# A change to a kernel

A Trainium2 kernel in raw Bass. Each change is traced through the code before it is run; then its result is given, and at the end why.

## The inputs

From the reference program:

~~~python
kernel_name = 'mk_decoder_postln_d2_seqx_r4_151b4e'
~~~

The reference program's inputs, by name, type and shape:

~~~text
x: float32 [16, 128, 512]
ctx_2048: float32 [16, 128, 512]
L0_attn_wq_down: float32 [512, 192]
L0_attn_q_norm_w: float32 [192]
L0_attn_wq_up: float32 [192, 2048]
L0_attn_wq_rope: float32 [192, 1024]
L0_attn_wkv_down: float32 [512, 128]
L0_attn_kv_norm_w: float32 [128]
L0_attn_wkv_up: float32 [128, 4096]
L0_attn_wk_rope: float32 [512, 64]
L0_attn_wo: float32 [2048, 512]
L0_xattn_W_q: float32 [128, 512]
L0_xattn_W_kv: float32 [128, 1024]
L0_xattn_W_out: float32 [512, 128]
L0_xattn_b_out: float32 [128]
L0_ffn_in_gamma: float32 [512]
L0_ffn_in_beta: float32 [512]
L0_ffn_agg_w: float32 [512, 512]
L0_ffn_agg_b: float32 [512]
L0_ffn_pn_gamma: float32 [512]
L0_ffn_pn_beta: float32 [512]
L0_ffn_d1_w: float32 [512, 2048]
L0_ffn_d1_b: float32 [2048]
L0_ffn_d2_w: float32 [2048, 512]
L0_ffn_d2_b: float32 [512]
L0_ffn_bc_w: float32 [512, 512]
L0_ffn_bc_b: float32 [512]
L0_ffn_gate_w: float32 [512, 512]
L0_ffn_gate_b: float32 [512]
L0_ffn_out_gamma: float32 [512]
L0_ffn_out_beta: float32 [512]
L1_attn_Wq: float32 [512, 512]
L1_attn_bq: float32 [512]
L1_attn_Wk: float32 [512, 512]
L1_attn_bk: float32 [512]
L1_attn_Wv: float32 [512, 512]
L1_attn_bv: float32 [512]
L1_attn_Wo: float32 [512, 512]
L1_attn_bo: float32 [512]
L1_xattn_w: float32 [512]
L1_xattn_u: float32 [512]
L1_ffn_w1: float32 [2048, 512]
L1_ffn_w2: float32 [512, 2048]
~~~

## The kernel

This version passes the check below. Parts that the changes do not touch are left out, as marked.

~~~python
from contextlib import ExitStack
import concourse.bass as bass
from concourse import mybir
F32 = mybir.dt.float32
F32R = mybir.dt.float32r
BF16 = mybir.dt.bfloat16
ACT = mybir.ActivationFunctionType
ALU = mybir.AluOpType
X = mybir.AxisListType.X
B, T, D = 16, 128, 512
NC = D // 128
H0, QR, KVR, DN, DR = 16, 192, 128, 128, 64
# ... lines 13 to 17 left out
    def __init__(self, ctx, nc, name, uses, shared=None):
# ... lines 19 to 22 left out
        self.before = {}
# ... lines 24 to 27 left out
        self.after = {u: self.before[u] + parts for u, parts in uses}
# ... lines 29 to 35 left out
class Steps:
    def __init__(self, ctx, nc, name, steps):
        self.sem = ctx.enter_context(nc.semaphore(name))
        self.steps = steps.split()
        self.n = len(self.steps)
        self.given = 0
    def did(self, step):
        assert self.steps[self.given % self.n] == step, (step, self.steps[self.given % self.n])
        self.given += 1
        return self.sem, 1
    def at(self, b, step):
        return b * self.n + self.steps.index(step) + 1
# ... lines 48 to 50 left out
def wait_apart(eng, sem, value, tick):
    eng.wait_ge(sem, value)
    eng.sem_inc(tick, 1)
def reciprocal_deviation(pool, moments, at, steps, b, var, rstd, power, eps, tick, one="eps", two="rstd"):
    wait_apart(pool, moments, at, tick)
# ... lines 56 to 58 left out
def layer0_attention(nc, dram):
    with ExitStack() as ctx:
        def sb(name, shape, dt=F32):
            return ctx.enter_context(nc.sbuf_tensor(name, shape, dt))
        def sem(name):
            return ctx.enter_context(nc.semaphore(name))
# ... lines 65 to 182 left out
        at = Bank(ctx, nc, "at", [("x", 1), ("c", 4), ("p0", 1), ("p1", 1), ("p2", 1), ("p3", 1), ("k0", 1), ("k1", 1)])
# ... lines 184 to 195 left out
        rms_ready = Steps(ctx, nc, "rms_steps", "eps rstd")
# ... lines 197 to 202 left out
        n1_rstd = Steps(ctx, nc, "norm1_rstd_steps", "eps rstd")
# ... lines 204 to 215 left out
        n2_rstd = Steps(ctx, nc, "norm2_rstd_steps", "eps rstd")
# ... lines 217 to 557 left out
        def _(dve):
            for bank in banks:
                dve.engine_nop().then_inc(bank.drained, START)
            def attn(b, s):
# ... lines 562 to 596 left out
                if s - 2 in SC:
                    g = SC.index(s - 2)
                    dve.wait_ge(a_exp, b * 4 + g + 1)
                    dve.reciprocal(ainv[:, g, :], asum[:, g, :]).then_inc(a_inv, 1)
# ... lines 601 to 620 left out
            def inverse(b, t):
                bank = xs[t % 2]
                dve.wait_ge(bank.drained, bank.read(b, f"s{t}"))
                dve.reciprocal(xinv[:, t % 4:t % 4 + 1], xsum[:, t % 4:t % 4 + 1]).then_inc(x_inv, 1)
# ... lines 625 to 753 left out
def thought(nc, dram, W, ident, identb, tick, tick2, second_in):
    with ExitStack() as ctx:
        def sb(name, shape, dt=F32):
            return ctx.enter_context(nc.sbuf_tensor(name, shape, dt))
# ... lines 758 to 785 left out
        with ExitStack() as c:
            act_s = Steps(c, nc, "first_scalar", "tT")
            dve_s = Steps(c, nc, "first_vector", "stats moments normed scaled t th")
            pool_s = Steps(c, nc, "first_gpsimd", "power ones eps rstd")
            pe_s = Steps(c, nc, "first_tensor", "t agg")
# ... lines 791 to 805 left out
            def _(pool):
                pool.memset(power[:], -0.5).then_inc(*pool_s.did("power"))
                pool.memset(ones[:], 1.0).then_inc(*pool_s.did("ones"))
                pool.wait_ge(dve_s.sem, dve_s.at(0, "moments"))
# ... lines 810 to 813 left out
            def _(dve):
                dve.wait_ge(weights_in, 64)
                dve.bn_stats(st[:, 0:6], th[:]).then_inc(*dve_s.did("stats"))
                dve.wait_ge(dve_s.sem, dve_s.at(0, "stats"))
                dve.bn_aggr(st[:, 6:8], st[:, 0:6]).then_inc(*dve_s.did("moments"))
# ... lines 819 to 843 left out
        with ExitStack() as c:
            act_s = Steps(c, nc, "steps_scalar", "g0 g1 w1b g2 w2b g3")
            dve_s = Steps(c, nc, "steps_vector", "stats moments normed scaled t biased "
                          "sum1 mean1 inv1 a10 a11 a12 a13 shift1 diag1 sum2 mean2 inv2 a2 shift2 diag2")
            pool_s = Steps(c, nc, "steps_gpsimd", "eps rstd")
# ... lines 849 to 871 left out
            def _(pool):
                with pool.Fori(0, K_STEPS) as k:
                    reciprocal_deviation(pool, dve_s.sem, dve_s.at(k, "moments"), pool_s, k, st[:, 7:8], rs[:],
                                         power[:], 1e-6, tick)
            @block.vector
            def _(dve):
# ... lines 878 to 887 left out
                with dve.Fori(0, K_STEPS) as k:
                    dve.wait_ge(dy.drained, k * 1 + START)
                    dve.bn_stats(st[:, 0:6], th[:]).then_inc(*dve_s.did("stats"))
                    wait_apart(dve, dve_s.sem, dve_s.at(k, "stats"), tick2)
                    dve.bn_aggr(st[:, 6:8], st[:, 0:6]).then_inc(*dve_s.did("moments"))
# ... lines 893 to 906 left out
                    dve.reciprocal(winv[:], wscale[:]).then_inc(*dve_s.did("inv1"))
                    dve.wait_ge(dve_s.sem, dve_s.at(k, "inv1"))
# ... lines 909 to 925 left out
                    dve.reciprocal(winv[:, 0:1], wscale[:, 0:1]).then_inc(*dve_s.did("inv2"))
# ... lines 927 to 1033 left out
        with ExitStack() as c:
            steps = Steps(c, nc, "last_steps", "turned tT bc summed halved")
# ... lines 1036 to 1061 left out
                dve.wait_ge(steps.sem, steps.at(0, "bc"))
                dve.tensor_tensor(t[:], ps[0:B, :], small["bcb"][:], ALU.add).then_inc(*order["summed"])
                dve.wait_ge(steps.sem, steps.at(0, "summed"))
                dve.tensor_scalar(t[:], t[:], 0.5, None, ALU.mult).then_inc(*order["halved"])
H1, D1 = 16, 32
def second_layer(nc, dram, W, ident, identb, tick, tick2, second_in):
    with ExitStack() as ctx:
        def sb(name, shape, dt=F32):
            return ctx.enter_context(nc.sbuf_tensor(name, shape, dt))
        def sem(name):
            return ctx.enter_context(nc.semaphore(name))
        gate, wq, wk, wv = (W[n] for n in ("gate", "wq1", "wk1", "wv1"))
        wo = sb("wo1", [128, NC, D])
        rows = {n: sb(n, [128, D]) for n in ("gb", "og", "ob", "bo")}
        cols = {n: sb(n, [128, 4]) for n in ("bq", "bk", "bv", "wu", "ww")}
        causal = sb("causal2", [128, 128])
        power = sb("power2", [128, 1])
        wreset = sb("wreset", [128, NC, T])
        reset = sb("reset", [128, NC, T])
        x2 = sb("x2t", [128, D])
        hb = sb("hbt", [128, D])
        xT = sb("xTt", [128, NC, 128])
        tg = sb("tg", [128, D])
        r3 = sb("r3", [128, D])
        st = sb("st3", [128, 8])
        rs = sb("rs3", [128, 1])
        st4 = sb("st4", [128, 8])
        rs4 = sb("rs4", [128, 1])
        x3b = sb("x3b", [128, D])
        r4 = sb("r4", [128, D])
        x3T = sb("x3Tt", [128, NC, 128])
        qT = sb("qT1", [128, 4, 128])
        kT = sb("kT1", [128, 4, 128])
        v = sb("v1", [128, D])
        p = sb("p1", [128, 4, D])
        pT = sb("pT1", [128, 4, D])
        pmax = sb("pmax", [128, 4, 4])
        psum = sb("psum", [128, 4, 4])
        pinv = sb("pinv", [128, 4, 4])
        oT = sb("oT1", [128, 4, 128])
        x4 = sb("x4", [128, D])
        x4r = sb("x4r", [128, D])
        cx = sb("cx", [128, D])
        kk = sb("kk", [128, D])
        vv = sb("vv", [128, D])
        uk = sb("uk", [128, D])
        on = sb("on", [128, D + 1])
        pn = sb("pn", [128, D + 1])
        qn = sb("qn", [128, D + 1])
        ob_ = sb("obefore", [128, D])
        no = sb("no", [128, D])
        ae = sb("ae", [128, 2, D])
        a2 = sb("a2e2", [128, 2, D])
        r5 = sb("r5", [128, D])
        x5 = sb("x5", [128, D])
        st5 = sb("st5", [128, 8])
        rs5 = sb("rs5", [128, 1])
        sc = sb("sc", [128, 8])
        tq = sb("tq", [128, D])
        hmax = sb("hmax", [128, 4])
        xq = sb("xq", [128, D], BF16)
        xqT = sb("xqT", [128, NC, 128], BF16)
        h = sb("h1", [128, HID])
        hq = sb("hq", [128, HID], BF16)
        hqT = sb("hqT", [128, NH, 128], BF16)
        e = Bank(ctx, nc, "e", [("x2T", 1), ("gate", 1)])
        f = [Bank(ctx, nc, "f0", [("x3T", 1), ("s0", 1), ("p0", 1), ("o", 1), ("y", 1)]),
             Bank(ctx, nc, "f1", [("q", 1), ("s1", 1), ("p1", 1)]),
             Bank(ctx, nc, "f2", [("k", 1), ("s2", 1), ("p2", 1)]),
             Bank(ctx, nc, "f3", [("v", 1), ("s3", 1), ("p3", 1)])]
        kv = Bank(ctx, nc, "kv", [("kT", 1), ("vT", 1)])
        g = [Bank(ctx, nc, "g0", [("wkv", 1), ("h0", 1), ("h2", 1), ("t0", 1), ("t2", 1), ("y", 1)]),
             Bank(ctx, nc, "g1", [("xq", 1), ("h1", 1), ("h3", 1), ("t1", 1), ("t3", 1)])]
        weights_in = sem("second_weights_loaded")
        wo_in = sem("output_matrix_loaded")
        set_up = sem("recurrence_tables_made")
        x2_in, hb_in, cx_in, stored = sem("x2_loaded"), sem("half_broadcast_loaded"), sem("ctx2_loaded"), sem("out_stored")
# ... lines 1139 to 1145 stand in the diff
        A3 = Steps(ctx, nc, "stage3_scalar", "x4r expo expn")
        P3 = Steps(ctx, nc, "stage3_gpsimd", "uk before wo ev")
        D4 = Steps(ctx, nc, "stage4_vector", "stats moments x5 amax clip inv127 s127 m127 round bound "
                   "hm0 hm1 hm2 hm3 hmax hclip hinv hs127 hm127 hround0 hbound0 hround1 hbound1 scaled stats6 moments6 out")
        A4 = Steps(ctx, nc, "stage4_scalar", "xq g0 g1 g2 g3 hq0 hq1")
        P4 = Steps(ctx, nc, "stage4_gpsimd", "eps rstd eps6 rstd6")
        SLOTS = 9
        def pipeline(eng, stages):
            def iteration(i):
                for s in range(SLOTS):
                    for lead, stage in stages:
                        if not isinstance(i, int) or 0 <= i + lead < B:
                            stage(i + lead, s)
            for i in range(-4, 0):
                iteration(i)
            with eng.Fori(0, B - 4) as i:
                iteration(i)
            for i in range(B - 4, B):
                iteration(i)
        def first(b):
            return isinstance(b, int) and b == 0
        block = ctx.enter_context(nc.Block())
        def row(name, b):
            return dram[name][bass.ds(b, 1)].rearrange("o p n -> (o p) n") if not isinstance(b, int) else dram[name][b]
        @block.sync
        def _(sp):
            sp.dma_start(x2[:], dram["x2"][0]).then_inc(x2_in, 16)
            sp.dma_start(wo[:], dram["wo1"]).then_inc(wo_in, 16)
            sp.dma_start(hb[:], dram["hb"][0:1, :].to_broadcast([128, D])).then_inc(hb_in, 16)
            sp.dma_start(cx[:], dram["ctx"][0]).then_inc(cx_in, 16)
            for n, tile in rows.items():
                sp.dma_start(tile[:], dram[n].to_broadcast([128, D])).then_inc(weights_in, 16)
            for n, tile in cols.items():
                sp.dma_start(tile[:], dram[n]).then_inc(weights_in, 16)
            def next_x2(b, s):
                if s == 1 and not (isinstance(b, int) and b == B - 1):
                    sp.wait_ge(D1_.sem, D1_.at(b, "x2sum"))
                    sp.wait_ge(x2_in, b * 16 + 16)
                    sp.dma_start(x2[:], row("x2", b + 1)).then_inc(x2_in, 16)
                    sp.wait_ge(hb_in, b * 16 + 16)
                    sp.dma_start(hb[:], dram["hb"][bass.ds(b + 1, 1), :].to_broadcast([128, D])).then_inc(hb_in, 16)
            def next_ctx(b, s):
                if s == 1 and not (isinstance(b, int) and b == B - 1):
                    sp.wait_ge(kv.filled, kv.full(b, "vT"))
                    sp.wait_ge(cx_in, b * 16 + 16)
                    sp.dma_start(cx[:], row("ctx", b + 1)).then_inc(cx_in, 16)
            def store(b, s):
                if s == 8:
                    sp.wait_ge(D4.sem, D4.at(b, "out"))
                    sp.dma_start(row("out", b), r5[:]).then_inc(stored, 16)
            pipeline(sp, ((0, store), (1, next_ctx), (3, next_x2)))
            sp.wait_ge(stored, B * 16 + START)
        @block.tensor
        def _(pe):
            def turn(bank, use, b, src, to=None):
                pe.wait_ge(bank.drained, bank.empty(b, use))
                half = src.dtype == BF16
                dst = bank.t[:].bitcast(BF16) if half else bank.t[:]
                for c in range(4):
                    mm = pe.transpose(dst[:, c * 128:(c + 1) * 128], src[:, c * 128:(c + 1) * 128],
                                      identb[:] if half else ident[:])
                mm.then_inc(bank.filled, 1)
            def stage1(b, s):
                if s == 5:
                    pe.wait_ge(x2_in, b * 16 + 16)
                    turn(e, "x2T", b, x2[:])
                if s == 6:
                    pe.wait_ge(e.drained, e.read(b, "x2T"))
                    for c in range(NC):
                        mm = pe.matmul(e.t[:], xT[:, c, :], gate[:, c, :], start=(c == 0), stop=(c == NC - 1))
                    mm.then_inc(e.filled, 1)
            def stage2a(b, s):
                if s == 4:
                    pe.wait_ge(D1_.sem, D1_.at(b, "x3"))
                    turn(f[0], "x3T", b, r3[:])
                if s == 5:
                    pe.wait_ge(f[0].drained, f[0].read(b, "x3T"))
# ... lines 1223 to 1242 left out
            def stage2b(b, s):
# ... lines 1244 to 1262 left out
            def stage3(b, s):
                if s == 0:
                    pe.wait_ge(D2.sem, D2.at(b, "x4"))
                    turn(kv, "kT", b, x4[:])
# ... lines 1267 to 1269 left out
            def stage4(b, s):
# ... lines 1271 to 1276 left out
                if s in (3, 4):
                    if s == 3:
                        pe.wait_ge(g[1].drained, g[1].read(b, "xq"))
                    for n in (2 * s - 6, 2 * s - 5):
                        bank = g[n % 2]
                        pe.wait_ge(bank.drained, bank.empty(b, f"h{n}"))
                        for c in range(NC):
                            mm = pe.matmul(bank.t[:], xqT[:, c, :], W["w1q"][:, c, n * D:(n + 1) * D],
                                           start=(c == 0), stop=(c == NC - 1))
                        mm.then_inc(bank.filled, 1)
                if s == 6:
                    for n in range(4):
                        pe.wait_ge(A4.sem, A4.at(b, f"hq{n // 2}"))
                        turn(g[n % 2], f"t{n}", b, hq[:, n * D:(n + 1) * D])
                if s == 7:
                    pe.wait_ge(g[1].drained, g[1].read(b, "t3"))
                    pe.wait_ge(g[0].drained, g[0].empty(b, "y"))
                    for c in range(NH):
                        mm = pe.matmul(g[0].t[:], hqT[:, c, :], W["w2q"][:, c, :], start=(c == 0), stop=(c == NH - 1))
                    mm.then_inc(g[0].filled, 1)
            pe.wait_ge(second_in, 4 * 16)
            pipeline(pe, ((1, stage3), (2, stage2b), (3, stage2a), (4, stage1), (0, stage4)))
        @block.scalar
        def _(act):
            def drain(bank, use, b, out, **kw):
                act.wait_ge(bank.filled, bank.full(b, use))
                src = bank.t[:].bitcast(BF16)[:, 0:D] if out.dtype == BF16 else bank.t[:]
                act.activation(out, src, ACT.Copy, **kw).then_inc(bank.drained, 1)
            def flat(t):
                return t.rearrange("p c m -> p (c m)")
            def stage1(b, s):
                if s == 5:
                    drain(e, "x2T", b, flat(xT[:]))
                if s == 6:
                    act.wait_ge(e.drained, e.read(b, "gate"))
                    act.activation(tg[:], tg[:], ACT.Tanh, scale=0.5).then_inc(*A1.did("tanh"))
            def stage2a(b, s):
                if s == 4:
                    drain(f[0], "x3T", b, flat(x3T[:]))
                if s == 5:
                    drain(f[3], "v", b, v[:])
                if s == 7:
                    for j in range(4):
                        act.wait_ge(D2.sem, D2.at(b, f"max{j}"))
                        for m in range(4):
                            tile = p[:, j, m * 128:(m + 1) * 128]
                            ex = act.activation(tile, tile, ACT.Exp, bias=pmax[:, j, m:m + 1], accum_out=psum[:, j, m:m + 1])
                        ex.then_inc(*A2.did(f"exp{j}"))
            def stage2b(b, s):
                if s in (0, 1):
                    for j in (2 * s, 2 * s + 1):
                        drain(f[j], f"p{j}", b, pT[:, j, :])
            def stage3(b, s):
                if s == 0:
                    drain(kv, "kT", b, kk[:])
                if s == 1:
                    if not first(b):
                        act.wait_ge(g[0].drained, g[0].read(b - 1, "wkv"))
                    act.activation(x4r[:], x4[:], ACT.Copy).then_inc(*A3.did("x4r"))
                if s == 2:
                    act.wait_ge(D3.sem, D3.at(b, "e"))
                    act.activation(ae[:], ae[:], ACT.Exp).then_inc(*A3.did("expo"))
                    act.wait_ge(D3.sem, D3.at(b, "e2"))
                    act.activation(a2[:], a2[:], ACT.Exp).then_inc(*A3.did("expn"))
            def stage4(b, s):
                if s == 2:
                    act.wait_ge(D4.sem, D4.at(b, "bound"))
                    act.activation(xq[:], tq[:], ACT.Copy, bias=-MAGIC).then_inc(*A4.did("xq"))
                    drain(g[1], "xq", b, flat(xqT[:]))
                if s == 4:
                    for n in range(4):
                        act.wait_ge(g[n % 2].drained, g[n % 2].read(b, f"h{n}"))
                        act.activation(h[:, n * D:(n + 1) * D], h[:, n * D:(n + 1) * D], ACT.Gelu_apprx_tanh)\
                            .then_inc(*A4.did(f"g{n}"))
                if s == 6:
                    for n in range(2):
                        act.wait_ge(D4.sem, D4.at(b, f"hbound{n}"))
                        act.activation(hq[:, n * HID // 2:(n + 1) * HID // 2], h[:, n * HID // 2:(n + 1) * HID // 2], ACT.Copy,
# ... lines 1355 to 1361 stand in the diff
            pool.memset(power[:], -0.5).then_inc(*cst.did("power"))
            pool.memset(causal[:], 0.0).then_inc(*cst.did("causal"))
            pool.memset(reset[:], 0.0).then_inc(*cst.did("reset"))
            pool.memset(on[:, 0:1], 0.0).then_inc(*cst.did("w"))
            pool.memset(pn[:, 0:1], 0.0)
            pool.memset(qn[:, 0:1], 0.0).then_inc(*cst.did("z"))
            pool.wait_ge(cst.sem, cst.at(0, "z"))
            pool.affine_select(out=causal[:], in_=causal[:], compare_op=ALU.is_ge, fill=MASKED, base=0,
                               pattern=[[-1, 128]], channel_multiplier=1).then_inc(*cst.did("mask"))
            pool.memset(reset[:, :, 0:1], NEVER).then_inc(*cst.did("r"))
            pool.wait_ge(weights_in, 9 * 16)
            pool.wait_ge(cst.sem, cst.at(0, "r"))
            pool.tensor_tensor(wreset[:], reset[:], cols["ww"][:].rearrange("p (c o) -> p c o", o=1)
                               .to_broadcast([128, NC, T]), ALU.add).then_inc(*cst.did("resets"))
            pool.wait_ge(cst.sem, cst.at(0, "resets"))
            pool.sem_inc(set_up, 1)
            def stage1(b, s):
                if s == 7:
                    reciprocal_deviation(pool, D1_.sem, D1_.at(b, "moments"), P1, b, st[:, 7:8], rs[:], power[:], 1e-6,
                                         tick, "epsf", "rstdf")
                if s == 8:
                    pool.wait_ge(D1_.sem, D1_.at(b, "normed"))
                    pool.tensor_tensor(r3[:], r3[:], rows["og"][:], ALU.mult).then_inc(*P1.did("og"))
                    pool.wait_ge(P1.sem, P1.at(b, "og"))
                    pool.tensor_tensor(r3[:], r3[:], rows["ob"][:], ALU.add).then_inc(*P1.did("ob"))
            def stage1b(b, s):
                if s == 1:
                    reciprocal_deviation(pool, D1_.sem, D1_.at(b, "moments3"), P1, b, st[:, 7:8], rs[:], power[:], 1e-5,
                                         tick, "eps3", "rstd3")
            def stage2a(b, s):
                if s == 4:
                    pool.wait_ge(D1_.sem, D1_.at(b, "x3"))
# ... lines 1394 to 1402 stand in the diff
                        op.then_inc(*P2.did(f"norm{j}"))
            def stage2b(b, s):
                if s == 2:
                    reciprocal_deviation(pool, D2.sem, D2.at(b, "moments"), P2, b, st4[:, 7:8], rs4[:], power[:], 1e-5,
                                         tick)
            def stage3(b, s):
                if s == 0:
                    pool.wait_ge(kv.drained, kv.read(b, "kT"))
                    pool.tensor_tensor(uk[:].rearrange("p (c t) -> p c t", c=NC), kk[:].rearrange("p (c t) -> p c t", c=NC),
                                       cols["wu"][:].rearrange("p (c o) -> p c o", o=1).to_broadcast([128, NC, T]),
                                       ALU.add).then_inc(*P3.did("uk"))
                if s == 1:
                    pool.wait_ge(D3.sem, D3.at(b, "on"))
                    pool.tensor_tensor(ob_[:], on[:, 0:D], reset[:].rearrange("p c t -> p (c t)"), ALU.add)\
                        .then_inc(*P3.did("before"))
                    pool.wait_ge(P3.sem, P3.at(b, "before"))
                    pool.tensor_tensor(a2[:, 0, :].rearrange("p (c t) -> p c t", c=NC),
                                       ob_[:].rearrange("p (c t) -> p c t", c=NC),
                                       cols["ww"][:].rearrange("p (c o) -> p c o", o=1).to_broadcast([128, NC, T]),
                                       ALU.add).then_inc(*P3.did("wo"))
                if s == 3:
                    pool.wait_ge(A3.sem, A3.at(b, "expo"))
                    pool.tensor_tensor(uk[:], ae[:, 1, :], vv[:], ALU.mult).then_inc(*P3.did("ev"))
            def stage4(b, s):
                if s == 0:
                    reciprocal_deviation(pool, D4.sem, D4.at(b, "moments"), P4, b, st5[:, 7:8], rs5[:], power[:], 1e-5,
                                         tick, "eps", "rstd")
                if s == 7:
                    reciprocal_deviation(pool, D4.sem, D4.at(b, "moments6"), P4, b, st5[:, 7:8], rs5[:], power[:], 1e-5,
                                         tick, "eps6", "rstd6")
            pipeline(pool, ((0, stage4), (1, stage3), (2, stage2b), (3, stage1b), (3, stage2a), (4, stage1)))
        @block.vector
        def _(dve):
            for bank in [e, *f, kv, *g]:
                dve.engine_nop().then_inc(bank.drained, START)
            dve.engine_nop().then_inc(stored, START)
            dve.wait_ge(weights_in, 9 * 16)
            dve.wait_ge(set_up, 1)
            def wide(ap):
                return ap.rearrange("p (c t) -> p c t", c=4)
            def each(ap):
                return ap.rearrange("p (c o) -> p c o", o=1).to_broadcast([128, 4, 128])
            def moments(steps, b, tile, stats, one, two):
                dve.bn_stats(stats[:, 0:6], tile).then_inc(*steps.did(one))
                wait_apart(dve, steps.sem, steps.at(b, one), tick2)
                dve.bn_aggr(stats[:, 6:8], stats[:, 0:6]).then_inc(*steps.did(two))
            def after(steps, b, step):
                dve.wait_ge(steps.sem, steps.at(b, step))
            def stage1(b, s):
                if s == 6:
                    dve.wait_ge(e.filled, e.full(b, "gate"))
                    dve.tensor_tensor(tg[:], e.t[:], rows["gb"][:], ALU.add).then_inc(e.drained, 1)
                if s == 7:
                    dve.wait_ge(A1.sem, A1.at(b, "tanh"))
                    dve.wait_ge(hb_in, b * 16 + 16)
                    if not first(b):
                        dve.wait_ge(f[0].filled, f[0].full(b - 1, "x3T"))
                        dve.wait_ge(P2.sem, P2.at(b - 1, "x3b"))
                    dve.scalar_tensor_tensor(r3[:], tg[:], 1.0, hb[:], ALU.add, ALU.mult).then_inc(*D1_.did("gsum"))
                    after(D1_, b, "gsum")
                    dve.tensor_tensor(r3[:], r3[:], x2[:], ALU.add).then_inc(*D1_.did("mixed"))
                    after(D1_, b, "mixed")
                    moments(D1_, b, r3[:], st, "stats", "moments")
                if s == 8:
                    dve.wait_ge(P1.sem, P1.at(b, "rstdf"))
                    dve.tensor_scalar(r3[:], r3[:], st[:, 6:7], rs[:, 0:1], ALU.subtract, ALU.mult)\
                        .then_inc(*D1_.did("normed"))
            def stage1b(b, s):
                if s == 1:
                    dve.wait_ge(P1.sem, P1.at(b, "ob"))
                    dve.tensor_tensor(r3[:], r3[:], x2[:], ALU.add).then_inc(*D1_.did("x2sum"))
                    after(D1_, b, "x2sum")
                    moments(D1_, b, r3[:], st, "stats3", "moments3")
                if s == 2:
                    dve.wait_ge(P1.sem, P1.at(b, "rstd3"))
                    dve.tensor_scalar(r3[:], r3[:], st[:, 6:7], rs[:, 0:1], ALU.subtract, ALU.mult).then_inc(*D1_.did("x3"))
            def stage2a(b, s):
                if s == 5:
                    for bank, use, out, bias in ((f[1], "q", qT, "bq"), (f[2], "k", kT, "bk")):
                        dve.wait_ge(bank.filled, bank.full(b, use))
                        dve.tensor_tensor(out[:], wide(bank.t[:]), each(cols[bias][:]), ALU.add).then_inc(bank.drained, 1)
                if s == 6:
                    for j in range(4):
                        dve.wait_ge(f[j].filled, f[j].full(b, f"s{j}"))
                        dve.scalar_tensor_tensor(wide(p[:, j, :]), wide(f[j].t[:]), float(D1) ** -0.5, spread(causal[:], 4),
                                                 ALU.mult, ALU.add).then_inc(f[j].drained, 1)
# ... lines 1489 to 1497 stand in the diff
                    dve.tensor_tensor(oT[:], wide(f[0].t[:]), each(cols["bv"][:]), ALU.add).then_inc(f[0].drained, 1)
                if s == 2:
                    dve.wait_ge(f[0].filled, f[0].full(b, "y"))
                    dve.wait_ge(P2.sem, P2.at(b, "x3b"))
                    dve.tensor_tensor(r4[:], f[0].t[:], x3b[:], ALU.add).then_inc(f[0].drained, 1)
                    dve.wait_ge(f[0].drained, f[0].read(b, "y"))
                    moments(D2, b, r4[:], st4, "stats", "moments")
                if s == 3:
                    dve.wait_ge(P2.sem, P2.at(b, "rstd"))
                    if not first(b):
                        dve.wait_ge(kv.filled, kv.full(b - 1, "kT"))
                        dve.wait_ge(A3.sem, A3.at(b - 1, "x4r"))
                    dve.tensor_scalar(x4[:], r4[:], st4[:, 6:7], rs4[:, 0:1], ALU.subtract, ALU.mult).then_inc(*D2.did("x4"))
            def stage3(b, s):
                if s == 0:
                    dve.wait_ge(kv.drained, kv.read(b, "kT"))
                    dve.tensor_tensor_scan(on[:, 1:D + 1], wreset[:].rearrange("p c t -> p (c t)"), kk[:], NEVER,
                                           ALU.add, ALU.max).then_inc(*D3.did("on"))
                if s == 1:
                    dve.wait_ge(kv.filled, kv.full(b, "vT"))
                    dve.tensor_copy(vv[:], kv.t[:]).then_inc(kv.drained, 1)
                if s == 2:
                    dve.wait_ge(P3.sem, P3.at(b, "before"))
                    if not first(b):
                        dve.wait_ge(g[0].filled, g[0].full(b - 1, "wkv"))
                    dve.tensor_tensor(no[:], ob_[:], uk[:], ALU.max).then_inc(*D3.did("no"))
                    after(D3, b, "no")
                    dve.tensor_tensor(ae[:, 0, :], ob_[:], no[:], ALU.subtract).then_inc(*D3.did("a"))
                    dve.tensor_tensor(ae[:, 1, :], uk[:], no[:], ALU.subtract).then_inc(*D3.did("e"))
                    dve.wait_ge(P3.sem, P3.at(b, "wo"))
                    dve.tensor_tensor(a2[:, 0, :], a2[:, 0, :], on[:, 1:D + 1], ALU.subtract).then_inc(*D3.did("a2"))
                    dve.tensor_tensor(a2[:, 1, :], kk[:], on[:, 1:D + 1], ALU.subtract).then_inc(*D3.did("e2"))
                if s == 3:
                    dve.wait_ge(A3.sem, A3.at(b, "expn"))
                    dve.tensor_tensor(kk[:], a2[:, 1, :], vv[:], ALU.mult).then_inc(*D3.did("e2v"))
                    after(D3, b, "e2v")
                    dve.tensor_tensor_scan(pn[:, 1:D + 1], a2[:, 0, :], kk[:], 0.0, ALU.mult, ALU.add)\
                        .then_inc(*D3.did("p"))
                    dve.tensor_tensor_scan(qn[:, 1:D + 1], a2[:, 0, :], a2[:, 1, :], 0.0, ALU.mult, ALU.add)\
                        .then_inc(*D3.did("q"))
                if s == 4:
                    after(D3, b, "q")
                    dve.tensor_tensor(no[:], ae[:, 0, :], pn[:, 0:D], ALU.mult).then_inc(*D3.did("ap"))
                    after(D3, b, "ap")
                    dve.wait_ge(P3.sem, P3.at(b, "ev"))
                    dve.tensor_tensor(no[:], no[:], uk[:], ALU.add).then_inc(*D3.did("num"))
                    dve.tensor_tensor(kk[:], ae[:, 0, :], qn[:, 0:D], ALU.mult).then_inc(*D3.did("aq"))
                    after(D3, b, "aq")
                    dve.tensor_tensor(kk[:], kk[:], ae[:, 1, :], ALU.add).then_inc(*D3.did("den"))
                if s == 5:
                    after(D3, b, "den")
                    dve.reciprocal(kk[:], kk[:]).then_inc(*D3.did("inv"))
                    after(D3, b, "inv")
                    dve.tensor_tensor(no[:], no[:], kk[:], ALU.mult).then_inc(*D3.did("y"))
            def stage4(b, s):
                def scales(n, steps):
                    top, clip, inv, s127, m127 = steps
                    k = slice(n, n + 1)
                    after(D4, b, top)
                    dve.tensor_scalar(sc[:, k], sc[:, k], 1e-5, None, ALU.max).then_inc(*D4.did(clip))
                    after(D4, b, clip)
                    dve.reciprocal(sc[:, n + 1:n + 2], sc[:, k]).then_inc(*D4.did(inv))
                    after(D4, b, inv)
                    dve.tensor_scalar(sc[:, n + 2:n + 3], sc[:, n + 1:n + 2], 127.0, None, ALU.mult).then_inc(*D4.did(s127))
                    dve.tensor_scalar(sc[:, n + 3:n + 4], sc[:, k], 1.0 / 127.0, None, ALU.mult).then_inc(*D4.did(m127))
                def quantise(tile, out, n, steps):
                    m127, rnd, bound = steps
                    after(D4, b, m127)
                    dve.tensor_scalar(out, tile, sc[:, n + 2:n + 3], MAGIC, ALU.mult, ALU.add).then_inc(*D4.did(rnd))
                    after(D4, b, rnd)
                    dve.tensor_scalar(out, out, MAGIC + 127.0, MAGIC - 128.0, ALU.min, ALU.max).then_inc(*D4.did(bound))
                def chunk_maximum(n):
                    dve.wait_ge(A4.sem, A4.at(b, f"g{n}"))
                    dve.tensor_reduce(hmax[:, n:n + 1], h[:, n * D:(n + 1) * D], X, ALU.max, apply_absolute_value=True)\
                        .then_inc(*D4.did(f"hm{n}"))
                if s == 0:
                    dve.wait_ge(g[0].filled, g[0].full(b, "wkv"))
                    dve.wait_ge(A3.sem, A3.at(b, "x4r"))
                    dve.tensor_tensor(x5[:], g[0].t[:], x4r[:], ALU.add).then_inc(g[0].drained, 1)
                    dve.wait_ge(g[0].drained, g[0].read(b, "wkv"))
                    moments(D4, b, x5[:], st5, "stats", "moments")
                if s == 1:
                    dve.wait_ge(P4.sem, P4.at(b, "rstd"))
                    dve.tensor_scalar(x5[:], x5[:], st5[:, 6:7], rs5[:, 0:1], ALU.subtract, ALU.mult).then_inc(*D4.did("x5"))
                    after(D4, b, "x5")
                    dve.tensor_reduce(sc[:, 0:1], x5[:], X, ALU.max, apply_absolute_value=True).then_inc(*D4.did("amax"))
                    scales(0, "amax clip inv127 s127 m127".split())
                    quantise(x5[:], tq[:], 0, "m127 round bound".split())
                if s in (3, 4):
                    for n in (2 * s - 6, 2 * s - 5):
                        bank = g[n % 2]
                        dve.wait_ge(bank.filled, bank.full(b, f"h{n}"))
                        dve.scalar_tensor_tensor(h[:, n * D:(n + 1) * D], bank.t[:], sc[:, 3:4],
                                                 W["s1"][:, n * D:(n + 1) * D], ALU.mult, ALU.mult).then_inc(bank.drained, 1)
                if s == 5:
                    for n in range(4):
                        chunk_maximum(n)
                    after(D4, b, "hm3")
                    dve.tensor_reduce(sc[:, 4:5], hmax[:], X, ALU.max).then_inc(*D4.did("hmax"))
                    scales(4, "hmax hclip hinv hs127 hm127".split())
                    for n in range(2):
                        half = h[:, n * HID // 2:(n + 1) * HID // 2]
                        quantise(half, half, 4, ("hm127", f"hround{n}", f"hbound{n}"))
                if s == 6:
                    for n in (1, 3):
                        dve.wait_ge(g[1].filled, g[1].full(b, f"t{n}"))
                        dve.tensor_copy(hqT[:, 4 * n:4 * n + 4, :].rearrange("p c m -> p (c m)"),
                                        g[1].t[:].bitcast(BF16)[:, 0:D]).then_inc(g[1].drained, 1)
                if s == 7:
                    dve.wait_ge(g[0].filled, g[0].full(b, "y"))
                    dve.wait_ge(stored, b * 16 + START)
                    dve.scalar_tensor_tensor(r5[:], g[0].t[:], sc[:, 7:8], W["s2"][:], ALU.mult, ALU.mult)\
                        .then_inc(g[0].drained, 1)
                    dve.wait_ge(g[0].drained, g[0].read(b, "y"))
                    dve.tensor_tensor(r5[:], r5[:], x5[:], ALU.add).then_inc(*D4.did("scaled"))
                    after(D4, b, "scaled")
                    moments(D4, b, r5[:], st5, "stats6", "moments6")
                if s == 8:
                    dve.wait_ge(P4.sem, P4.at(b, "rstd6"))
                    dve.tensor_scalar(r5[:], r5[:], st5[:, 6:7], rs5[:, 0:1], ALU.subtract, ALU.mult).then_inc(*D4.did("out"))
            pipeline(dve, ((0, stage4), (1, stage3), (2, stage2b), (3, stage1b), (3, stage2a), (4, stage1)))
def build(nc, dram):
    layer0_attention(nc, dram)
    with ExitStack() as ctx:
        def sb(name, shape, dt=F32):
            return ctx.enter_context(nc.sbuf_tensor(name, shape, dt))
        W = {"w1q": sb("w1q", [128, NC, HID], BF16), "w2q": sb("w2q", [128, NH, D], BF16),
             "s1": sb("s1", [128, HID]), "s2": sb("s2", [128, D])}
        W.update({n: sb(n, [128, NC, D]) for n in ("gate", "wq1", "wk1", "wv1")})
        second_in = ctx.enter_context(nc.semaphore("second_matrices_loaded"))
        ident = sb("identf", [128, 128])
        identb = sb("identb", [128, 128], BF16)
        tick = ctx.enter_context(nc.semaphore("gpsimd_waits2"))
        tick2 = ctx.enter_context(nc.semaphore("vector_waits2"))
        with ExitStack() as c:
            made = c.enter_context(nc.semaphore("identities_made"))
            block = c.enter_context(nc.Block())
            @block.gpsimd
            def _(pool):
                pool.memset(ident[:], 0.0).then_inc(made, 1)
                pool.memset(identb[:], 0.0).then_inc(made, 1)
                pool.wait_ge(made, 2)
                for m in (ident, identb):
                    pool.affine_select(out=m[:], in_=m[:], compare_op=ALU.not_equal, fill=1.0, base=0,
                                       pattern=[[-1, 128]], channel_multiplier=1).then_inc(made, 1)
        thought(nc, dram, W, ident, identb, tick, tick2, second_in)
        second_layer(nc, dram, W, ident, identb, tick, tick2, second_in)
def layouts(i):
    import numpy as np
    a = {k: np.asarray(v) for k, v in i.items()}
    rows = lambda w: np.ascontiguousarray(w.reshape(-1, 128, w.shape[1]).transpose(1, 0, 2))
    up = a["L0_attn_wkv_up"].reshape(KVR, H0, DN + 128)
    freq = np.float32(1.0) / np.float32(10000.0) ** (np.arange(0, DR, 2, dtype=np.float32) / np.float32(DR))
    angle = np.outer(np.arange(T, dtype=np.float32), freq)
    scale = np.float32(1.0) / np.sqrt(np.float32(DN + DR))
    cos, sin = np.cos(angle), np.sin(angle)
    out = {
        "x": a["x"], "ctx": a["ctx_2048"],
        "wd": rows(np.concatenate([a["L0_attn_wq_down"], a["L0_attn_wkv_down"], a["L0_attn_wk_rope"]], axis=1)),
        "wqT": a["L0_attn_wq_up"].reshape(QR, H0, DN).transpose(2, 1, 0),
        "wkT": up[:, :, :DN].transpose(2, 1, 0),
        "wvT": up[:, :, DN:].transpose(2, 1, 0),
        "wo0": a["L0_attn_wo"].reshape(H0, 128, D).transpose(1, 0, 2),
        "wqr": a["L0_attn_wq_rope"].reshape(2, QC, H0 * DR).transpose(1, 0, 2),
        "qnw": a["L0_attn_q_norm_w"].reshape(2, QC).T,
        "kvnw": a["L0_attn_kv_norm_w"].reshape(KVR, 1),
        "cosk": cos, "sink": sin,
        "cosq": np.tile(np.repeat((cos * scale).T, 2, axis=0), (2, 1)),
        "sinq": np.tile(np.repeat((sin * scale).T, 2, axis=0), (2, 1)),
        "wqx": a["L0_xattn_W_q"], "wkvx": a["L0_xattn_W_kv"],
        "wox": a["L0_xattn_W_out"].reshape(HX, DX, 128).transpose(1, 0, 2),
        "bout": a["L0_xattn_b_out"].reshape(128, 1),
    }
    line = lambda name: a[name].reshape(1, -1)
    column = lambda name: a[name].reshape(NC, 128).T
    out.update({
        "ing": line("L0_ffn_in_gamma"), "inb": line("L0_ffn_in_beta"), "aggb": line("L0_ffn_agg_b"),
        "png": line("L0_ffn_pn_gamma"), "pnb": line("L0_ffn_pn_beta"), "d1b": line("L0_ffn_d1_b"),
        "d2b": line("L0_ffn_d2_b"), "bcb": line("L0_ffn_bc_b"), "gb": line("L0_ffn_gate_b"),
        "og": line("L0_ffn_out_gamma"), "ob": line("L0_ffn_out_beta"), "bo": line("L1_attn_bo"),
        "agg": rows(a["L0_ffn_agg_w"]), "bc": rows(a["L0_ffn_bc_w"]), "gate": rows(a["L0_ffn_gate_w"]),
        "d1": rows(a["L0_ffn_d1_w"]), "d2": rows(a["L0_ffn_d2_w"]),
        "w1": a["L1_ffn_w1"].reshape(K_STEPS, 4, 128, D).transpose(0, 2, 1, 3),
        "w2": a["L1_ffn_w2"].reshape(K_STEPS, 128, HID),
        "wq1": rows(a["L1_attn_Wq"].T), "wk1": rows(a["L1_attn_Wk"].T), "wv1": rows(a["L1_attn_Wv"].T),
        "wo1": rows(a["L1_attn_Wo"].T),
        "bq": column("L1_attn_bq"), "bk": column("L1_attn_bk"), "bv": column("L1_attn_bv"),
        "wu": column("L1_xattn_u"), "ww": column("L1_xattn_w"),
    })
    return {k: np.ascontiguousarray(v) for k, v in out.items()}
def kernel(**inputs):
    import concourse.bacc as bacc
    from concourse.bass_utils import run_bass_kernel_spmd
    nc = bacc.Bacc("TRN2", target_bir_lowering=False, num_devices=1)
    arrays = layouts(inputs)
    dram = {k: nc.dram_tensor(f"dram_{k}_in", v.shape, mybir.dt.from_np(v.dtype), kind="ExternalInput").ap()
            for k, v in arrays.items()}
    dram["out"] = nc.dram_tensor("out", (B, T, D), F32, kind="ExternalOutput").ap()
    dram["x2"] = nc.dram_tensor("dram_x2", (B, T, D), F32, kind="Internal").ap()
    dram["hb"] = nc.dram_tensor("dram_hb", (B, D), F32, kind="Internal").ap()
    build(nc, dram)
    result = run_bass_kernel_spmd(nc, [{f"dram_{k}_in": v for k, v in arrays.items()}], core_ids=[0])
    return result.results[0]["out"]
~~~

## The check

Each version is built for the chip and then run in the instruction-level simulator with its race detector on. The run must end, and the outputs must be finite and agree with the reference within bounds. A version can fail by a data race, a semaphore race, a deadlock, NaN or inf, wrong values, a read of memory that it has not written, or a refusal by the build. The simulator fills memory that was never written with NaN and refuses most reads of bytes that still belong to an earlier tile. The race detector takes semaphore waits and drains, with what follows from them, as order. Queue order serves between TensorE's matmuls and transposes, except in the row-tile case below; on another engine it does not order a compute instruction's write after an earlier compute instruction's read, whatever the distance. It also counts as data races, when nothing orders them, two engines on one PSUM bank and 32-partition quadrant, reads included; two matmuls from different row tiles of one tiling mode into one bank and quadrant; and two Pool instructions in which different Q7 cores both read or both write the same 16 partitions, the cores being counted from each operand's start partition. A wait on an engine's compute instruction covers its earlier compute instructions. Most reads of SBUF or PSUM bytes last written under another tensor's name are refused, padding included.

## Change 1, to the kernel above

~~~diff
--- before.py
+++ after.py
@@ -1139,7 +1139,7 @@
         D1_ = Steps(ctx, nc, "stage1_vector", "gsum mixed stats moments normed x2sum stats3 moments3 x3")
         A1 = Steps(ctx, nc, "stage1_scalar", "tanh")
         P1 = Steps(ctx, nc, "stage1_gpsimd", "epsf rstdf og ob eps3 rstd3")
-        D2 = Steps(ctx, nc, "stage2_vector", "max0 max1 max2 max3 inv stats moments x4")
+        D2 = Steps(ctx, nc, "stage2_vector", "max0 max1 max2 max3 inv0 inv1 stats moments x4")
         A2 = Steps(ctx, nc, "stage2_scalar", "exp0 exp1 exp2 exp3")
         P2 = Steps(ctx, nc, "stage2_gpsimd", "x3b norm0 norm1 norm2 norm3 eps rstd")
         D3 = Steps(ctx, nc, "stage3_vector", "on no a e a2 e2 e2v p q ap num aq den inv y")
@@ -1355,7 +1355,7 @@
                                        bias=-MAGIC).then_inc(*A4.did(f"hq{n}"))
                     for n in (0, 2):
                         drain(g[0], f"t{n}", b, flat(hqT[:, 4 * n:4 * n + 4, :]))
-            pipeline(act, ((0, stage4), (1, stage3), (2, stage2b), (3, stage2a), (4, stage1)))
+            pipeline(act, ((4, stage1), (0, stage4), (1, stage3), (2, stage2b), (3, stage2a)))
         @block.gpsimd
         def _(pool):
             cst = Steps(ctx, nc, "constants_gpsimd", "power causal reset w z mask r resets")
@@ -1394,9 +1394,9 @@
                     if not first(b):
                         pool.wait_ge(f[0].drained, f[0].read(b - 1, "y"))
                     pool.tensor_tensor(x3b[:], r3[:], rows["bo"][:], ALU.add).then_inc(*P2.did("x3b"))
-                if s == 8:
-                    wait_apart(pool, D2.sem, D2.at(b, "inv"), tick)
-                    for j in range(4):
+                if s in (7, 8):
+                    wait_apart(pool, D2.sem, D2.at(b, f"inv{s - 7}"), tick)
+                    for j in (2 * s - 14, 2 * s - 13):
                         for m in range(4):
                             tile = p[:, j, m * 128:(m + 1) * 128]
                             op = pool.tensor_scalar(tile, tile, pinv[:, j, m:m + 1], 1.0, ALU.mult, ALU.mult)
@@ -1489,9 +1489,10 @@
                         dve.wait_ge(f[j].drained, f[j].read(b, f"s{j}"))
                         dve.tensor_reduce(pmax[:, j, :], wide(p[:, j, :]), X, ALU.max, negate=True)\
                             .then_inc(*D2.did(f"max{j}"))
-                if s == 8:
-                    dve.wait_ge(A2.sem, A2.at(b, "exp3"))
-                    dve.reciprocal(pinv[:], psum[:]).then_inc(*D2.did("inv"))
+                if s in (7, 8):
+                    n = s - 7
+                    dve.wait_ge(A2.sem, A2.at(b, f"exp{2 * n + 1}"))
+                    dve.reciprocal(pinv[:, 2 * n:2 * n + 2, :], psum[:, 2 * n:2 * n + 2, :]).then_inc(*D2.did(f"inv{n}"))
             def stage2b(b, s):
                 if s == 1:
                     dve.wait_ge(f[0].filled, f[0].full(b, "o"))
~~~

### Trace

1. The hunks in order.
 - Hunk 1: `D2` step list, "inv" becomes "inv0 inv1", so the semaphore `stage2_vector` counts 9 per batch instead of 8.
 - Hunk 2: the scalar engine's `pipeline` tuple moves `(4, stage1)` from last to first, so the slot order is stage1, stage4, stage3, stage2b, stage2a. It touches the waits on `e.filled`, `e.drained`, `A1`, `A4`, `D4`.
 - Hunk 3: gpsimd stage2a normalises p[:, 0:2] in slot 7 and p[:, 2:4] in slot 8, after `inv0` and `inv1`.
 - Hunk 4: vector stage2a takes the reciprocal of `psum` into `pinv` in two halves, slots 7 and 8.

2. Hunk 1: does `did` still meet its order assertion? Emission on the vector engine in iteration i: stage2b (lead 2) at s 2 gives stats and moments, at s 3 gives x4, then stage2a (lead 3) gives max0..max3 at s 6, inv0 at s 7, inv1 at s 8. For i = -3, batch 0 gives six steps; i = -2 gives stats, moments, x4 of batch 0, then six of batch 1. That is the listed cycle of 9. The Fori body emits one whole cycle, x4 included, so the epilogue starts in phase. Values for batch 1: max0 = 10, inv0 = 14, inv1 = 15, moments = 17, x4 = 18. All printed users go through `D2.at`, and the printed lines no longer name "inv".

3. Hunk 4: does the half reciprocal read `psum` too early? For n = 0 the wait is `A2.at(b, "exp1")`. The scalar engine's increment for exp1 sits on the fourth activation of j = 1, and a wait on an engine's compute instruction covers its earlier compute instructions, so psum[:, 0:2, :] is complete. The scalar engine may meanwhile write psum[:, 2:4, :], which are other bytes. For n = 1 the wait is exp3. The views are [128, 2, 4] on both sides, fp32 in SBUF, legal for a vector reciprocal. Closed by the exp1 wait.

4. Hunk 3: with s = 7 the loop is j in (0, 1), with s = 8 it is (2, 3), so norm0..norm3 come in the `P2` order. Slot 7 waits `D2.at(b, "inv0")`, which the vector engine issues only after exp1; the in-place write to p[:, 0:2] therefore follows both the exponentials and pinv. Can gpsimd in slot 7 stall something? Its order there is stage4 (moments6), stage2a (inv0), stage1 (moments). The vector engine issues in slot 7 stage4, stage2a, stage1, the same order, and inv0 needs only exp1, which the scalar engine reaches after max0 and max1 of vector slot 6. No cycle appears. The overwriting of `pinv` in the next batch rests on the tensor engine's transposes of p, whose lines are left out; the printed part shows the next batch's vector work waiting on `f[j].full(b, f"s{j}")` first.

5. Hunk 2, slots without trouble. Stage1 on the scalar engine acts only at s 5 and s 6. At s 5, `drain(e, "x2T", b, ...)` waits for the tensor engine's transpose of x2. At that slot the scalar stage4 has nothing (it acts at s 2, 4, 6), and the only other printed work there is stage2a's `drain(f[3], "v", ...)`. The tensor engine's stage1 transposes come after its stage2a slot 5 projections, and those do not need the drain of v from this batch to be issued. The f3 drain merely falls behind the x2T drain. The move is harmless at s 5 on the printed lines.

6. Hunk 2 at s 6. The scalar queue in slot 6 is now:
 - stage1(i+4): `act.wait_ge(e.drained, e.read(b, "gate"))`, then the tanh;
 - stage4(i): `act.wait_ge(D4.sem, D4.at(b, f"hbound{n}"))`, then the two casts that give hq0 and hq1, then the drains of t0 and t2.
 Before the change the two stood the other way round. Who raises `e.drained` to the "gate" value? The vector engine's stage1 at s 6: `dve.tensor_tensor(tg[:], e.t[:], rows["gb"][:], ALU.add).then_inc(e.drained, 1)`. The only other printed increments of it are START and the scalar x2T drains. The x2T of batch i+5 is later in the scalar queue, so it cannot supply the count.

7. Question: does the vector engine reach that add without hq from the scalar engine? Its tuple is `((0, stage4), (1, stage3), (2, stage2b), (3, stage1b), (3, stage2a), (4, stage1))`, so in slot 6 stage4(i) comes before stage1(i+4). Stage4 at s 6 reads `dve.wait_ge(g[1].filled, g[1].full(b, f"t{n}"))` for n = 1, then 3. Bank g1 receives t1 from the tensor engine's stage4 at s 6, whose loop begins with `pe.wait_ge(A4.sem, A4.at(b, f"hq{n // 2}"))` at n = 0 and so wants hq0 before any transpose.

8. First trips. For i = -4..-1 the index of stage4 is negative and the guard `0 <= i + lead < B` drops it, so slot 6 on the vector engine has no t1 wait. Batches 0 to 3 pass through stage1 freely. The Fori starts at i = 0 and contains both stages: stage4(0) and stage1(4).
 - Slots 0 to 5 with i = 0: stage4 runs to hbound1 on the vector engine in slot 5, fed by g0..g3 of scalar slot 4, ahead of the disputed point.
 - Slot 6, tensor engine: stage1(4) issues the gate matmuls and fills e; stage4(0) then waits for hq0.
 - Slot 6, vector engine: stage4(0) waits for t1 in g1.
 - Slot 6, scalar engine: stage1(4) waits for `e.drained` gate of batch 4.
 The scalar engine wants the vector engine's gate add; the vector engine is held at t1; t1 wants the tensor engine's transposes; those want hq0, which is behind the scalar wait.

9. Can another path break the ring? The Trainium skill states that ScalarE and VectorE queues are strict FIFO, so neither the hq0 cast nor the gate add can overtake the blocked wait before it. The tensor engine's reordering concerns weight loads and does not meet a semaphore. The gpsimd engine does not raise `A4`, g1.filled or e.drained. A middle trip (i = 6) would have the same shape; only the last four (i = 12..15) lose stage1, and they are never reached.

10. Weighing. Hunks 1, 3 and 4 keep their counts, waits and disjoint halves. Hunk 2 closes a cycle among scalar, vector and tensor engines in slot 6 of the first Fori trip, on every schedule, independent of data. No earlier fault emerged in the prologue. The run is expected to stop there with every engine waiting.

Verdict before the run: it deadlocks (chance of passing: 3 in 100).

### Result

The version deadlocked.

~~~text
DeadlockException: Deadlock detected!
simulate(): machine quiescent with 7 timeline(s) still parked — deadlock:
  Core 0: ACT waits for DVE, DVE waits for PE, PE waits for ACT.
  The program has branches, so an instruction said to be still to come may never run.
  Core 0: ACT is stuck at I-7314 (Activation, kernel.py:1312): e_drained (Sem193) is 10 and must be >= 11. DVE I-8429 (TensorTensor, kernel.py:1454) would add 1, but comes 16 instructions after I-8391, where DVE is stuck; 1 more instruction would add to it.
  Core 0: DVE is stuck at I-8391 (TensorCopy, kernel.py:1605): g1_filled (Sem206) is 3 and must be >= 4. PE I-6396 (Matmult, kernel.py:1205) adds 1 on each pass of its loop, and PE is stuck in that loop at I-6539; 24 more instructions would add to it.
  Core 0: PE is stuck at I-6539 (RegisterAlu, just before kernel.py:1205): stage4_scalar (Sem225) is 5 and must be >= 6. ACT I-7256 (Activation, kernel.py:1344) adds 1 on each pass of its loop, and ACT is stuck in that loop at I-7314; 34 more instructions would add to it.
  Core 0: PL is stuck at I-7746 (EventSemaphore, just before kernel.py:56): stage4_vector (Sem224) is 23 and must be >= 26. DVE I-8151 (BNStats, kernel.py:1446) adds 1 on each pass of its loop, and DVE is stuck in that loop at I-8391; 134 more instructions would add to it.
  Core 0: SP is stuck at I-9050 (FusedRegOps, just before kernel.py:1195): stage4_vector (Sem224) is 23 and must be >= 27. DVE I-8151 (BNStats, kernel.py:1446) adds 1 on each pass of its loop, and DVE is stuck in that loop at I-8391; 134 more instructions would add to i
~~~

## Trying a fix

Steps 6 to 8 found it: ACT needs batch 4's gate add (`e_drained` 10 of 11), DVE needs t1 (`g1_filled` 3 of 4), PE needs hq0 (`stage4_scalar` 5 of 6). The scalar tuple must put stage4 before stage1; stage1 can still precede the rest.

~~~diff
--- before.py
+++ after.py
@@ -1356,5 +1356,5 @@
                     for n in (0, 2):
                         drain(g[0], f"t{n}", b, flat(hqT[:, 4 * n:4 * n + 4, :]))
-            pipeline(act, ((4, stage1), (0, stage4), (1, stage3), (2, stage2b), (3, stage2a)))
+            pipeline(act, ((0, stage4), (4, stage1), (1, stage3), (2, stage2b), (3, stage2a)))
         @block.gpsimd
         def _(pool):
~~~

In slot 6 the casts to hq0 and hq1 again precede the tanh wait, so the transposes, t1 and the gate add can follow. Slot 5 keeps the x2T drain ahead of the v drain, an order the failing run already passed several times. No count changes. The remaining risk is a race in the split reciprocal, or one from the later v drain through left-out lines; the printed waits make either unlikely. Chance of passing: 91 in 100.

The patched version passed the check.

The pass confirms that stage4 ahead of stage1 on the scalar engine opens the ring, and shows no race in the split reciprocal or from the later v drain; the patched version was not run on a chip. It cures the fault by changing the issue order. It gives up stage1's place in front of stage4; in slot 5 the x2T drain still precedes the v drain. The scalar tuple is not the only place to mend, as "must" above has it: the vector tuple is printed too, and with its stage1 ahead of its stage4 the gate add would come before the t1 wait.

## Why change 1 failed

The deciding rule is in-order issue against the code's semaphore waits. The Trainium skill's PSUM page calls the ScalarE and VectorE queues strict FIFO, and PE stands at a semaphore wait, so a chip would hang too; that is not run. Before the change, the scalar engine issued the `hq` casts ahead of the tanh wait in slot 6, and that order protected these lines.

The trace in hindsight. The verdict before the run was right, and by the true cause. Steps 6 to 8 decided it, and the run stopped at the trip and slot they name. Step 2's numbers for batch 1 (10, 14, 15, 17, 18) hold; its remark that the printed lines no longer name "inv" is true of `D2` alone, since `D3` keeps a step of that name. Step 4 leaned on left-out lines for the reuse of `pinv`, and step 5 did so for the tensor engine's projections of slot 5, though it claims to rest on the printed lines. The result settles step 5 as far as batch 4: the value of `e_drained` includes that batch's x2T drain. The patched version keeps that slot 5 order and the split reciprocal of steps 3 and 4, and the check did not object to either.

To carry over. When stages are reordered in one engine's software pipeline, compare each slot with the other engines' stage order in every kind of trip, from the first in which the moved stage and any stage it passed are both active, and follow every wait to the increment that ends it and to the waits queued ahead of that increment.
